# A change to a kernel

A Trainium2 kernel in raw Bass. Each change is traced through the code before it is run; then its result is given, and at the end why.

## The inputs

From the reference program:

~~~python
kernel_name = 'mk_conv_seq_d2_conv_nhwc384_r4_8acd6d'
~~~

The reference program's inputs, by name, type and shape:

~~~text
x: float32 [16, 16, 16, 96]
L0_conv_n1_g: float32 [96]
L0_conv_n1_b: float32 [96]
L0_conv_w_in: float32 [96, 192]
L0_conv_b_in: float32 [192]
L0_conv_k_conv: float32 [3, 3, 1, 192]
L0_conv_on_g: float32 [192]
L0_conv_on_b: float32 [192]
L0_conv_w_out: float32 [192, 96]
L0_conv_b_out: float32 [96]
L0_conv_n2_g: float32 [96]
L0_conv_n2_b: float32 [96]
L0_conv_w1: float32 [96, 384]
L0_conv_b1: float32 [384]
L0_conv_w2: float32 [384, 96]
L0_conv_b2: float32 [96]
L1_conv_norm1_scale: float32 [96]
L1_conv_norm1_bias: float32 [96]
L1_conv_Wu: float32 [96, 96]
L1_conv_bu: float32 [96]
L1_conv_Wg: float32 [96, 96]
L1_conv_bg: float32 [96]
L1_conv_A: float32 [96, 96]
L1_conv_norm2_scale: float32 [96]
L1_conv_norm2_bias: float32 [96]
L1_conv_mlp_w1: float32 [96, 384]
L1_conv_mlp_b1: float32 [384]
L1_conv_mlp_w2: float32 [384, 96]
L1_conv_mlp_b2: float32 [96]
~~~

## The kernel

This version passes the check below. Parts that the changes do not touch are left out, as marked.

~~~python
from contextlib import ExitStack
import concourse.bass as bass
from concourse import mybir
F32 = mybir.dt.float32
F32R = mybir.dt.float32r
ALU = mybir.AluOpType
ACT = mybir.ActivationFunctionType
IMAGES, SIDE, D = 16, 16, 96
INNER, HIDDEN, STEPS = 2 * D, 4 * D, 8
DECAY, GAIN = 0.6, 0.4
P = 128
TOKENS = SIDE * SIDE
TILES = IMAGES // 2
TILE = 2 * TOKENS
CHUNKS = TILE // P
HB = INNER - P
HJ = HIDDEN // P
ROW = SIDE + 1
IMG = ROW * ROW
LEAD = ROW + 1
TAPS = [(dy, dx) for dy in (-1, 0, 1) for dx in (-1, 0, 1)]
EPS0, EPS1 = 1e-5, 1e-6
COLS = (["n1_g", "n1_b", "b_inA", "b_inB"] + [f"kA{t}" for t in range(9)] + [f"kB{t}" for t in range(9)]
# ... lines 24 to 27 left out
def tile_known(t):
    return not isinstance(t, int) or 0 <= t < TILES
def wait(engine, sem, count):
    if not isinstance(count, int) or count > 0:
        engine.wait_ge(sem, count)
def build(nc, x, cols_d, rows_d, w0_d, w1_d, mix_d, ident_d, out):
    x_d = x.rearrange("(t i p) f -> t p i f", i=2, p=P)
    out_d = out.rearrange("(t i p) f -> t p i f", i=2, p=P)
    with ExitStack() as ctx:
        def sb(name, cols, dt=F32, rows=P):
            return ctx.enter_context(nc.sbuf_tensor(name, [rows, cols], dt))
        def sem(name):
            return ctx.enter_context(nc.semaphore(name))
        bank = [ctx.enter_context(nc.psum_tensor(f"bank{b}", [P, 512], F32)) for b in range(8)]
# ... lines 42 to 44 left out
        w1 = sb("w1", 960)
# ... lines 46 to 50 left out
        wi_h, w1_h, m1_h, w3_h = (sb(n, c, F32R) for n, c in (("wi_h", 384), ("w1_h", 384), ("m1_h", 384), ("w3_h", 288)))
        wi_l, w1_l, m1_l, w3_l = (sb(n, c, F32R) for n, c in (("wi_l", 384), ("w1_l", 384), ("m1_l", 384), ("w3_l", 288)))
# ... lines 53 to 57 left out
        B = {n: bias[:, k:k + 1] for k, n in enumerate(
            ["inA", "inB", "b1_0", "b1_1", "b1_2", "m1_0", "m1_1", "m1_2", "u", "u_neg_half", "g_half", "v_half"])}
        def col(name, n=P):
            k = COLS.index(name)
            return cols[0:n, k:k + 1]
# ... lines 63 to 69 left out
        xn1, xn2, xn3, xn4 = (sb(f"xn{k}", CHUNKS * D) for k in (1, 2, 3, 4))
        xc1, xc2, xc3, xc4 = (sb(f"xc{k}", TILE) for k in (1, 2, 3, 4))
        xh1, xh2, xh3, xh4 = (sb(f"xh{k}", TILE, F32R) for k in (1, 2, 3, 4))
        xl1, xl2, xl3, xl4 = (sb(f"xl{k}", TILE, F32R) for k in (1, 2, 3, 4))
        SPAN_A, SPAN_B = LEAD + 2 * IMG + LEAD, LEAD + IMG + LEAD
# ... lines 75 to 78 left out
        mcA, mcB = sb("mcA", TILE), sb("mcB", TOKENS)
        xb, x2, x2b = sb("xb", CHUNKS * D), sb("x2", CHUNKS * D), sb("x2b", CHUNKS * D)
        hid = sb("hid", HJ * TILE)
# ... lines 82 to 95 left out
        block = ctx.enter_context(nc.Block())
        def x_tile(t):
            return x_all[:, bass.ts(t, CHUNKS * D)]
        def run(engine, body, first, steady, after, last):
            for i in range(first, steady):
                body(i)
            with engine.Fori(steady, after) as i:
                body(i)
            for i in range(after, last):
                body(i)
        def run0(engine, body):
            run(engine, body, -2, 2, TILES - 2, TILES + 2)
        def run1(engine, body):
            run(engine, body, -2, 2, TILES - 2, TILES + 2)
        @block.sync
        def _(sp):
            sp.dma_start(x_tile(0).rearrange("p (i f) -> p i f", i=2), x_d[0]).then_inc(s["x_loaded"], 16)
            sp.dma_start(cols[:, :], cols_d).then_inc(s["w0_loaded"], 16)
            sp.dma_start(ident[:, :], ident_d).then_inc(s["w0_loaded"], 16)
            sp.dma_start(w0[:, :], w0_d).then_inc(s["w0_loaded"], 16)
            sp.dma_start(rows[:, :], rows_d.broadcast_to([P, 3 * D])).then_inc(s["w0_loaded"], 16)
            sp.dma_start(mix[:, :].rearrange("p (k n) -> p k n", k=2),
                         mix_d.rearrange("(k p) n -> p k n", p=P)).then_inc(s["w0_loaded"], 16)
            sp.dma_start(w1[:, :], w1_d).then_inc(s["w1_loaded"], 16)
            for t in range(1, TILES):
                sp.wait_ge(s["x_loaded"], 16 * t)
                sp.dma_start(x_tile(t).rearrange("p (i f) -> p i f", i=2), x_d[t]).then_inc(s["x_loaded"], 16)
            with sp.Fori(0, TILES) as t:
                sp.wait_ge(s["y_ready"], t + 1)
                sp.dma_start(out_d[bass.ds(t, 1)].rearrange("t p i f -> (t p) i f"),
                             y[:, :].rearrange("p (i f) -> p i f", i=2)).then_inc(s["y_stored"], 16)
            sp.wait_ge(s["y_stored"], 16 * TILES)
        @block.gpsimd
        def _(pool):
# ... lines 130 to 134 left out
            pool.wait_ge(s["ones_set"], 5)
            def split_low(lo, v, hi):
                return pool.tensor_tensor(lo[0:D, :], v[0:D, :], hi[0:D, :].bitcast(F32), ALU.subtract)
            def inverse_std(rs, mv, eps, step, done):
                pool.tensor_tensor(rs[:, :], mv[:, 1:8:2], eps[:, :], ALU.add).then_inc(step, 1)
                pool.wait_ge(step, done + 1)
                pool.tensor_tensor(rs[:, :], rs[:, :], power[:, :], ALU.pow).then_inc(step, 1)
            def minus_mean(ng, mv, step):
                pool.tensor_tensor(ng[:, :], mv[:, 0:8:2], minus[:, :], ALU.mult).then_inc(step, 1)
            def normalize(xn, v, ng, rs, ready):
                for k in range(CHUNKS):
                    pool.tensor_scalar(xn[:, k * D:(k + 1) * D], v[:, k * D:(k + 1) * D], ng[:, k:k + 1],
                                       rs[:, k:k + 1], ALU.add, ALU.mult).then_inc(ready, 1)
            def add_row(res, v, row, ready):
                pool.tensor_tensor(res[:, :].rearrange("p (k c) -> p k c", c=D),
                                   v.rearrange("p (k c) -> p k c", c=D),
                                   row.unsqueeze(1).broadcast_to([P, CHUNKS, D]), ALU.add).then_inc(ready, 1)
            def body0(i):
                n, f, m, g = i + 2, i + 1, i - 1, i - 2
                if tile_known(g):
                    pool.wait_ge(s["x2_split"], 2 * g + 2)
                    wait(pool, s["hid_psum"], 3 * g)
                    split_low(xl2, xc2, xh2).then_inc(s["x2_lo"], 1)
                if tile_known(f):
                    pool.wait_ge(s["x1_split"], 2 * f + 2)
                    wait(pool, s["p_psum"], 2 * f)
                    split_low(xl1, xc1, xh1).then_inc(s["x1_lo"], 1)
                if tile_known(n):
                    pool.wait_ge(s["mv1_ready"], 4 * n + 4)
                    wait(pool, s["xn1_ready"], 4 * n)
                    minus_mean(ng1, mv1, s["ln1_step"])
                    inverse_std(rs1, mv1, eps0, s["ln1_step"], 4 * n + 1)
                    pool.wait_ge(s["ln1_step"], 4 * n + 3)
                    pool.tensor_tensor(ng1[:, :], ng1[:, :], rs1[:, :], ALU.mult).then_inc(s["ln1_step"], 1)
                if tile_known(m):
                    pool.wait_ge(s["x_loaded"], 16 * m + 16)
                    if isinstance(i, int) and i == 1:
                        pool.wait_ge(s["prep"], PREP_BROW)
                    wait(pool, s["x2_ready"], 4 * m)
                    add_row(xb, x_tile(m), brow[:, :], s["xb_ready"])
                    pool.wait_ge(s["mvm_ready"], 4 * m + 4)
                    inverse_std(rsm, mvm, eps0, s["lnm_step"], 2 * m)
                    pool.wait_ge(s["mv2_ready"], 4 * m + 4)
                    minus_mean(ng2, mv2, s["ln2_step"])
                    inverse_std(rs2, mv2, eps0, s["ln2_step"], 3 * m + 1)
                    wait(pool, s["x3_ready"], m)
                    pool.wait_ge(s["ln2_step"], 3 * m + 3)
                    wait(pool, s["tr2_done"], m)
                    add_row(x2b, x2[:, :], rows[:, D:2 * D], s["x2b_ready"])
                    normalize(xn2, x2, ng2, rs2, s["xn2_ready"])
            run0(pool, body0)
            def body1(i):
                n, f, m = i + 2, i + 1, i - 1
                if tile_known(m):
                    pool.wait_ge(s["mv4_ready"], 4 * m + 4)
                    wait(pool, s["xn4_ready"], 4 * m)
                    inverse_std(rs4, mv4, eps1, s["ln4_step"], 2 * m)
                if tile_known(f):
                    pool.wait_ge(s["x3_split"], 2 * f + 2)
                    wait(pool, s["ugv_psum"], 3 * f)
                    split_low(xl3, xc3, xh3).then_inc(s["x3_lo"], 1)
                if tile_known(m):
                    pool.wait_ge(s["x4_split"], 2 * m + 2)
                    wait(pool, s["hid1_psum"], 3 * m)
                    split_low(xl4, xc4, xh4).then_inc(s["x4_lo"], 1)
                if tile_known(n):
                    pool.wait_ge(s["mv3_ready"], 4 * n + 4)
                    wait(pool, s["xn3_ready"], 4 * n)
                    inverse_std(rs3, mv3, eps1, s["ln3_step"], 2 * n)
                if tile_known(m):
                    wait(pool, s["y_ready"], m)
                    add_row(x4b, x4[:, :], rows[:, 2 * D:3 * D], s["x4b_ready"])
            run1(pool, body1)
        @block.scalar
        def _(act):
            def split_high(xc, xh, src, done):
                act.activation(xc, src, ACT.Copy).then_inc(done, 1)
                act.activation(xh, src, ACT.Copy).then_inc(done, 1)
            def body0(i):
                n, f, m, g = i + 2, i + 1, i - 1, i - 2
                if tile_known(m):
                    for k in range(2):
# ... lines 217 to 219 left out
                        act.activation(local[:, k * 384:(k + 1) * 384], bank[4 + k][:, 0:384],
                                       ACT.Copy).then_inc(s["local_ready"], 1)
                if tile_known(f):
                    act.wait_ge(s["trx_done"], f + 1)
                    wait(act, s["x1_lo"], f)
                    wait(act, s["p_psum"], 2 * f)
                    split_high(xc1[0:D, :].rearrange("c (i p a) -> c i a p", i=2, a=2),
                               xh1[0:D, :].rearrange("c (i p a) -> c i a p", i=2, a=2),
                               bank[0][0:D, :].rearrange("c (i a p) -> c i a p", i=2, a=2), s["x1_split"])
                if tile_known(g):
                    act.wait_ge(s["tr2_done"], g + 1)
                    wait(act, s["x2_lo"], g)
                    wait(act, s["hid_psum"], 3 * g)
                    split_high(xc2[0:D, :], xh2[0:D, :], bank[1][0:D, :], s["x2_split"])
                if tile_known(n):
                    act.wait_ge(s["ln1_step"], 4 * n + 4)
                    act.wait_ge(s["x_loaded"], 16 * n + 16)
                    wait(act, s["trx_done"], n)
                    xt = x_tile(n)
                    for k in range(CHUNKS):
                        act.activation(xn1[:, k * D:(k + 1) * D], xt[:, k * D:(k + 1) * D], ACT.Identity,
                                       bias=ng1[:, k:k + 1], scale=rs1[:, k:k + 1]).then_inc(s["xn1_ready"], 1)
                if tile_known(m):
                    wait(act, s["mtr_done"], m)
                    wait(act, s["mvm_ready"], 4 * m)
                    for a in range(2):
                        act.wait_ge(s["mix_done"], 2 * m + a + 1)
                        act.activation(mixed[:, a * 384:(a + 1) * 384], bank[4 + a][:, 0:384],
                                       ACT.Copy).then_inc(s["mixed_ready"], 1)
                if tile_known(g):
                    wait(act, s["w2_done"], g)
                    for j in range(HJ):
                        act.wait_ge(s["hid_psum"], 3 * g + j + 1)
                        act.activation(hid[:, j * TILE:(j + 1) * TILE], bank[6 + j % 2][:, :], ACT.Gelu,
                                       bias=B[f"b1_{j}"]).then_inc(s["gelu_done"], 1)
                if tile_known(m):
                    act.wait_ge(s["mtr_done"], m + 1)
                    wait(act, s["wout_done"], m)
                    act.activation(mcA[:, :], bank[4][:, :], ACT.Copy).then_inc(s["mc_ready"], 1)
                    act.activation(mcB[:, :], bank[5][:, 0:TOKENS], ACT.Copy).then_inc(s["mc_ready"], 1)
                if tile_known(f):
                    act.wait_ge(s["p_psum"], 2 * f + 2)
                    if isinstance(i, int) and i == -1:
                        act.wait_ge(s["pads_zero"], 4)
                        act.wait_ge(s["prep"], PREP_BIAS0)
                    wait(act, s["conv_step"], 18 * f)
                    inA = pA[:, LEAD:LEAD + 2 * IMG].rearrange("c (i r w) -> c i r w", i=2, w=ROW)
                    act.activation(inA[:, :, 0:SIDE, 0:SIDE],
                                   bank[2][:, :].rearrange("c (i r w) -> c i r w", i=2, w=SIDE),
                                   ACT.Identity, bias=B["inA"]).then_inc(s["p_ready"], 1)
                    inB = pB[:, LEAD:LEAD + IMG].rearrange("c (r w) -> c r w", w=ROW)
                    act.activation(inB[:, 0:SIDE, 0:SIDE],
                                   bank[3][:, 0:TOKENS].rearrange("c (r w) -> c r w", w=SIDE),
                                   ACT.Identity, bias=B["inB"]).then_inc(s["p_ready"], 1)
            run0(act, body0)
            def body1(i):
                f, c, m = i + 1, i, i - 1
                def seed(k):
                    wait(act, s["q_ready"], 8 * c + k if k >= 2 else 8 * c)
                    act.activation(bank[k % 2][0:D, :], vh[0:D, :], ACT.Copy).then_inc(s["seeded"], 1)
                def gelu(j):
                    act.wait_ge(s["hid1_psum"], 3 * m + j + 1)
                    act.activation(hid1[:, j * TILE:(j + 1) * TILE], bank[6 + j % 2][:, :],
                                   ACT.Gelu_apprx_tanh, bias=B[f"m1_{j}"]).then_inc(s["gelu1_done"], 1)
                if tile_known(c):
                    wait(act, s["h8_ready"], c)
                    if isinstance(i, int) and i == 0:
                        act.wait_ge(s["bits_set"], 2)
                    act.wait_ge(s["ugv_psum"], 3 * c + 1)
                    act.activation(th[0:D, :], bank[3][0:D, :], ACT.Tanh, bias=B["g_half"][0:D],
                                   scale=0.5).then_inc(s["ugv_ready"], 1)
                    act.wait_ge(s["ugv_psum"], 3 * c + 2)
                    act.activation(nu[0:D, :], bank[4][0:D, :], ACT.Identity, bias=B["u_neg_half"][0:D],
                                   scale=-0.5).then_inc(s["ugv_ready"], 1)
                    act.wait_ge(s["ugv_psum"], 3 * c + 3)
                    act.activation(vh[0:D, :], bank[5][0:D, :], ACT.Identity,
                                   bias=B["v_half"][0:D]).then_inc(s["ugv_ready"], 1)
                    act.wait_ge(s["ugv_ready"], 3 * c + 3)
                    seed(0)
                    seed(1)
                if tile_known(f):
                    act.wait_ge(s["tr3_done"], f + 1)
                    wait(act, s["x3_lo"], f)
                    wait(act, s["ugv_psum"], 3 * f)
                    split_high(xc3[0:D, :], xh3[0:D, :], bank[2][0:D, :], s["x3_split"])
                if tile_known(c):
                    seed(2)
                if tile_known(m):
                    act.wait_ge(s["tr4_done"], m + 1)
                    wait(act, s["x4_lo"], m)
                    wait(act, s["hid1_psum"], 3 * m)
                    split_high(xc4[0:D, :], xh4[0:D, :], bank[2][0:D, :], s["x4_split"])
                if tile_known(c):
                    seed(3)
                    seed(4)
                    seed(5)
                if tile_known(m):
                    wait(act, s["m2_done"], m)
                    gelu(0)
                if tile_known(c):
                    seed(6)
                if tile_known(m):
                    gelu(1)
                    gelu(2)
            run1(act, body1)
        @block.vector
        def _(dve):
            def stats(st, mv, chunk, step, ready, t, between=lambda: None):
                for k in range(CHUNKS):
                    dve.bn_stats(st[:, 6 * k:6 * k + 6], chunk(k)).then_inc(step, 1)
                dve.wait_ge(step, 4 * t + 4)
                between()
                for k in range(CHUNKS):
                    dve.bn_aggr(mv[:, 2 * k:2 * k + 2], st[:, 6 * k:6 * k + 6]).then_inc(ready, 1)
            count = [0]
            def prep(instruction):
                count[0] += 1
                instruction.then_inc(s["prep"], 1)
                return count[0]
            def split_weight(v, hi, lo, width, done):
                dve.wait_ge(s["prep"], done)
                high = prep(dve.tensor_copy(hi[0:D, 0:width], v[0:D, 0:width]))
                dve.wait_ge(s["prep"], high)
                return prep(dve.tensor_tensor(lo[0:D, 0:width], v[0:D, 0:width],
                                              hi[0:D, 0:width].bitcast(F32), ALU.subtract))
            def w0s(name, n=P):
                return w0[0:n, W0[name][0]:W0[name][1]]
            def w1s(name, n=P):
                return w1[0:n, W1[name][0]:W1[name][1]]
            def scaled(res, v, factor, scale2=None):
                return prep(dve.tensor_scalar(res, v, factor, scale2, ALU.mult, ALU.bypass if scale2 is None else ALU.mult))
            def setup0():
                dve.wait_ge(s["w0_loaded"], 80)
                dve.wait_ge(s["ones_set"], 1)
                scaled(onbA[:, :], ones[:, :], col("on_bA"))
                scaled(onbB[:, :], ones[:, :], col("on_bB"))
                scaled(woA_f[:, :], w0s("w_outA"), col("on_gA"))
                done = scaled(woB_f[:, :], w0s("w_outB"), col("on_gB"))
                assert done == PREP_WOUT
                done = scaled(wi_f[0:D, :], w0s("w_in", D), col("n1_g", D))
                done = split_weight(wi_f, wi_h, wi_l, 384, done)
                assert done == PREP_WIN
                dve.wait_ge(s["prep_psum"], 1)
                for k, name in enumerate(("inA", "inB", "b1_0", "b1_1", "b1_2")):
                    done = prep(dve.tensor_tensor(B[name], bank[0][:, k:k + 1],
                                                  col({"inA": "b_inA", "inB": "b_inB"}.get(name, name)), ALU.add))
                assert done == PREP_BIAS0
                dve.wait_ge(s["prep_psum"], 2)
                done = prep(dve.tensor_tensor(brow[:, :], bank[1][:, 0:D], rows[:, 0:D], ALU.add))
                assert done == PREP_BROW
                dve.wait_ge(s["prep_psum"], 3)
                dve.wait_ge(s["pads_zero"], 4)
                for res, v, lo, hi in ((woA, woA_f, 0, P), (woB0, woB_f, 0, HB), (woB1, woB_f, HB, P)):
                    done = prep(dve.scalar_tensor_tensor(out=res[lo:hi, :], in0=bank[2][lo:hi, 0:D],
                                                         scalar=-1.0 / INNER, in1=v[lo:hi, :],
                                                         op0=ALU.mult, op1=ALU.add))
                assert done == PREP_WOC
                done = scaled(w1_f[0:D, :], w0s("w1", D), col("n2_g", D))
                done = split_weight(w1_f, w1_h, w1_l, 384, done)
                assert done == PREP_W1
# ... lines 380 to 404 left out
            def body0(i):
                n, c, m, g = i + 2, i, i - 1, i - 2
                def tap(k):
                    if not tile_known(c):
                        return
                    dy, dx = TAPS[k]
                    at = LEAD + dy * ROW + dx
                    srcA = pA[:, at:at + (2 * SIDE + 1) * ROW].rearrange("c (r w) -> c r w", w=ROW)[:, :, 0:SIDE]
                    srcB = pB[:, at:at + SIDE * ROW].rearrange("c (r w) -> c r w", w=ROW)[:, :, 0:SIDE]
                    for grp, (acc, src, kc) in enumerate(((cA, srcA, col(f"kA{k}")), (cB, srcB, col(f"kB{k}")))):
                        acc = acc[:, :].rearrange("c (r w) -> c r w", w=SIDE)
                        if k == 0:
                            dve.wait_ge(s["p_ready"], 2 * c + 1 + grp)
                            dve.tensor_scalar(acc, src, kc, None, ALU.mult).then_inc(s["conv_step"], 1)
                        else:
                            dve.wait_ge(s["conv_step"], 18 * c + 2 * k - 1 + grp)
                            dve.scalar_tensor_tensor(out=acc, in0=src, scalar=kc, in1=acc,
                                                     op0=ALU.mult, op1=ALU.add).then_inc(s["conv_step"], 1)
                if tile_known(c):
                    wait(dve, s["ltr_done"], 2 * c)
                if tile_known(n):
                    dve.wait_ge(s["x_loaded"], 16 * n + 16)
                    wait(dve, s["ln1_step"], 4 * n)
                    xt = x_tile(n)
                    stats(st1, mv1, lambda k: xt[:, k * D:(k + 1) * D], s["bn1_step"], s["mv1_ready"], n,
                          between=lambda: tap(0))
                else:
                    tap(0)
                for k in range(1, 4):
                    tap(k)
                if tile_known(m):
                    dve.wait_ge(s["mixed_ready"], 2 * m + 2)
                    wait(dve, s["lnm_step"], 2 * m)
                    stats(stm, mvm, lambda k: mixed[:, (k % 2) * 384 + (k // 2) * INNER:(k % 2) * 384 + (k // 2 + 1) * INNER],
                          s["bnm_step"], s["mvm_ready"], m, between=lambda: tap(4))
                else:
                    tap(4)
                for k in range(5, 7):
                    tap(k)
                if tile_known(g):
                    dve.wait_ge(s["x2b_ready"], g + 1)
                    dve.wait_ge(s["w2_done"], g + 1)
                    dve.tensor_tensor(x_tile(g), bank[0][:, 0:384], x2b[:, :], ALU.add).then_inc(s["x3_ready"], 1)
                tap(7)
                if tile_known(m):
                    dve.wait_ge(s["xb_ready"], m + 1)
                    dve.wait_ge(s["lnm_step"], 2 * m + 2)
                    wait(dve, s["xn2_ready"], 4 * m)
                    wait(dve, s["x2b_ready"], m)
                    dve.wait_ge(s["wout_done"], m + 1)
                    for k in range(CHUNKS):
                        dve.scalar_tensor_tensor(out=x2[:, k * D:(k + 1) * D], in0=bank[1][:, k * D:(k + 1) * D],
                                                 scalar=rsm[:, k:k + 1], in1=xb[:, k * D:(k + 1) * D],
                                                 op0=ALU.mult, op1=ALU.add).then_inc(s["x2_ready"], 1)
                    wait(dve, s["ln2_step"], 3 * m)
                    dve.wait_ge(s["x2_ready"], 4 * m + 4)
                    stats(st2, mv2, lambda k: x2[:, k * D:(k + 1) * D], s["bn2_step"], s["mv2_ready"], m,
                          between=lambda: tap(8))
                else:
                    tap(8)
            body0(-2)
            setup0()
            body0(-1)
            setup1()
            run(dve, body0, 0, 2, TILES - 2, TILES + 2)
            def body1(i):
                n, c, m, g = i + 2, i, i - 1, i - 2
                def step(k):
                    if tile_known(c):
                        dve.wait_ge(s["step_done"], 7 * c + k + 1)
                        dve.scalar_tensor_tensor(out=q[0:D, :], in0=th[0:D, :], scalar=1.0, in1=bank[k % 2][0:D, :],
                                                 op0=ALU.add, op1=ALU.mult).then_inc(s["q_ready"], 1)
                def normalize(xn, v, mv, rs, ready):
                    for k in range(CHUNKS):
                        dve.tensor_scalar(xn[:, k * D:(k + 1) * D], v[:, k * D:(k + 1) * D],
                                          mv[:, 2 * k:2 * k + 1], rs[:, k:k + 1],
                                          ALU.subtract, ALU.mult).then_inc(ready, 1)
                if tile_known(c):
                    dve.wait_ge(s["ugv_ready"], 3 * c + 2)
                    dve.scalar_tensor_tensor(out=q[0:D, :], in0=th[0:D, :], scalar=1.0, in1=nu[0:D, :],
                                             op0=ALU.add, op1=ALU.mult).then_inc(s["q_ready"], 1)
                if tile_known(m):
                    dve.wait_ge(s["trh_done"], m + 1)
                    wait(dve, s["xn4_ready"], 4 * m)
                    wait(dve, s["x4b_ready"], m)
                    dve.tensor_tensor(x4[:, :], bank[2][:, 0:384], x_tile(m), ALU.add).then_inc(s["x4_ready"], 1)
                    wait(dve, s["ln4_step"], 2 * m)
                    dve.wait_ge(s["x4_ready"], m + 1)
                    stats(st4, mv4, lambda k: x4[:, k * D:(k + 1) * D], s["bn4_step"], s["mv4_ready"], m,
                          between=lambda: step(0))
                else:
                    step(0)
                if tile_known(n):
                    dve.wait_ge(s["x3_ready"], n + 1)
                    wait(dve, s["ln3_step"], 2 * n)
                    wait(dve, s["xn3_ready"], 4 * n)
                    xt = x_tile(n)
                    stats(st3, mv3, lambda k: xt[:, k * D:(k + 1) * D], s["bn3_step"], s["mv3_ready"], n,
                          between=lambda: step(1))
                else:
                    step(1)
                if tile_known(m):
                    dve.wait_ge(s["ln4_step"], 2 * m + 2)
                    wait(dve, s["tr4_done"], m)
                    normalize(xn4, x4, mv4, rs4, s["xn4_ready"])
                if tile_known(g):
                    dve.wait_ge(s["x4b_ready"], g + 1)
                    wait(dve, s["y_stored"], 16 * g)
                    dve.wait_ge(s["m2_done"], g + 1)
                    dve.tensor_tensor(y[:, :], bank[7][:, 0:384], x4b[:, :], ALU.add).then_inc(s["y_ready"], 1)
                for k in range(2, 6):
                    step(k)
                if tile_known(n):
                    dve.wait_ge(s["ln3_step"], 2 * n + 2)
                    wait(dve, s["tr3_done"], n)
                    normalize(xn3, xt, mv3, rs3, s["xn3_ready"])
                step(6)
                if tile_known(c):
                    wait(dve, s["trh_done"], c)
                    dve.wait_ge(s["q_ready"], 8 * c + 8)
                    dve.scalar_tensor_tensor(out=h8[0:D, :], in0=nu[0:D, :], scalar=-2.0, in1=q[0:D, :],
                                             op0=ALU.mult, op1=ALU.add).then_inc(s["h8_ready"], 1)
            run1(dve, body1)
        @block.tensor
        def _(pe):
            def wc0(name, lo=0, hi=None, n=P):
                a, b = W0[name]
                return w0[0:n, a + lo:b if hi is None else a + hi]
            def wc1(name, lo=0, hi=None, n=P):
                a, b = W1[name]
                return w1[0:n, a + lo:b if hi is None else a + hi]
            def setup0():
                pe.wait_ge(s["w0_loaded"], 80)
                pe.matmul(bank[0][:, 0:1], wc0("w_in", 0, 128, D), col("n1_b", D), start=True, stop=True)
                pe.matmul(bank[0][:, 1:2], wc0("w_in", 128, 256, D), col("n1_b", D), start=True, stop=False)
                pe.matmul(bank[0][:, 1:2], wc0("w_in", 256, 384, D), col("n1_b", D), start=False, stop=True)
                for j in range(HJ):
                    last = pe.matmul(bank[0][:, 2 + j:3 + j], wc0("w1", j * P, (j + 1) * P, D), col("n2_b", D),
                                     start=True, stop=True)
                last.then_inc(s["prep_psum"], 1)
                pe.wait_ge(s["prep"], PREP_WOUT)
                pe.matmul(bank[1][:, 0:D], onbA[:, :], wc0("w_outA"), start=True, stop=False)
                pe.matmul(bank[1][:, 0:D], onbB[0:HB, :], wc0("w_outB", n=HB), start=False, stop=True)\
                  .then_inc(s["prep_psum"], 1)
                pe.matmul(bank[2][:, 0:D], ones[:, :], woA_f[:, :], start=True, stop=False)
                pe.matmul(bank[2][:, 0:D], ones[0:HB, :], woB_f[0:HB, :], start=False, stop=True)\
                  .then_inc(s["prep_psum"], 1)
            def setup1():
                pe.wait_ge(s["w1_loaded"], 16)
                pe.transpose(bank[4][0:D, 0:D], wc1("Wu", n=D), ident[0:D, 0:D]).then_inc(s["prep_psum"], 1)
                pe.matmul(bank[6][0:D, 0:1], wc1("Wu", n=D), col("c3", D), start=True, stop=True)
                pe.matmul(bank[6][0:D, 1:2], wc1("Wg", n=D), col("c3", D), start=True, stop=True)
                for j in range(HJ):
                    last = pe.matmul(bank[6][:, 2 + j:3 + j], wc1("m1", j * P, (j + 1) * P, D), col("c4", D),
                                     start=True, stop=True)
                last.then_inc(s["prep_psum"], 1)
                pe.wait_ge(s["prep"], PREP_WUT)
                pe.matmul(bank[5][0:D, 0:D], wuT[0:D, :], a_i[0:D, :], start=True, stop=True).then_inc(s["prep_psum"], 1)
                pe.wait_ge(s["prep"], PREP_BU)
                pe.matmul(bank[7][0:D, 0:1], a_i[0:D, :], B["u"][0:D], start=True, stop=True).then_inc(s["prep_psum"], 1)
            def transposes(dst, src, done):
                for k in range(CHUNKS):
                    last = pe.transpose(dst[0:D, k * P:(k + 1) * P], src[:, k * D:(k + 1) * D], ident[:, :])
                last.then_inc(done, 1)
            def three_passes(dst, wh, wl, xh, xl, first=True, last=True):
                pe.matmul(dst, wh, xh, start=first, stop=False)
                pe.matmul(dst, wh, xl, start=False, stop=False)
                return pe.matmul(dst, wl, xh, start=False, stop=last)
            def body0(i):
                f, m, g = i + 1, i - 1, i - 2
                if isinstance(i, int) and i == 1:
                    pe.wait_ge(s["prep"], PREP_ALL)
                if tile_known(m):
                    pe.wait_ge(s["conv_step"], 18 * m + 18)
                    wait(pe, s["mc_ready"], 2 * m)
                    for k in range(2):
                        for part, src in enumerate((cA[:, k * P:(k + 1) * P], cB[:, k * P:(k + 1) * P],
                                                    cA[:, 272 + k * P:272 + (k + 1) * P])):
                            last = pe.transpose(bank[4 + k][:, part * P:(part + 1) * P], src, ident[:, :])
                        last.then_inc(s["ltr_done"], 1)
                if tile_known(f):
                    pe.wait_ge(s["xn1_ready"], 4 * f + 4)
                    wait(pe, s["x3_ready"], f - 3)
                    if isinstance(i, int) and i == -1:
                        pe.wait_ge(s["prep"], PREP_BIAS0)
                    transposes(bank[0], xn1, s["trx_done"])
                if tile_known(g):
                    pe.wait_ge(s["xn2_ready"], 4 * g + 4)
                    pe.wait_ge(s["x2_ready"], 4 * g + 4)
                    transposes(bank[1], xn2, s["tr2_done"])
                if tile_known(m):
                    pe.wait_ge(s["local_ready"], 2 * m + 2)
                    for a in range(2):
                        for k in range(2):
                            last = pe.matmul(bank[4 + a][:, 0:384],
                                             mix[:, k * TOKENS + a * P:k * TOKENS + (a + 1) * P],
                                             local[:, k * 384:(k + 1) * 384], start=(k == 0), stop=(k == 1))
                        last.then_inc(s["mix_done"], 1)
                if tile_known(f):
                    pe.wait_ge(s["x1_lo"], f + 1)
                    pe.wait_ge(s["x1_split"], 2 * f + 2)
                    if isinstance(i, int) and i == -1:
                        pe.wait_ge(s["prep"], PREP_WOC)
                    wait(pe, s["p_ready"], 2 * f)
                    three_passes(bank[2][:, :], wi_h[0:D, 0:P], wi_l[0:D, 0:P], xh1[0:D, :], xl1[0:D, :])\
                        .then_inc(s["p_psum"], 1)
                    for im in range(2):
                        w = slice(P * (im + 1), P * (im + 2))
                        x_ = slice(TOKENS * im, TOKENS * (im + 1))
                        last = three_passes(bank[3][:, 0:TOKENS], wi_h[0:D, w], wi_l[0:D, w], xh1[0:D, x_],
                                            xl1[0:D, x_], first=(im == 0), last=(im == 1))
                    last.then_inc(s["p_psum"], 1)
                if tile_known(g):
                    pe.wait_ge(s["x2_lo"], g + 1)
                    pe.wait_ge(s["x2_split"], 2 * g + 2)
                    for j in range(HJ):
                        wait(pe, s["gelu_done"], 3 * g + max(j - 1, 0))
                        w = slice(P * j, P * (j + 1))
                        three_passes(bank[6 + j % 2][:, :], w1_h[0:D, w], w1_l[0:D, w], xh2[0:D, :], xl2[0:D, :])\
                            .then_inc(s["hid_psum"], 1)
                if tile_known(m):
                    pe.wait_ge(s["mixed_ready"], 2 * m + 2)
                    for im in range(2):
                        for a in range(2):
                            src = mixed[:, a * 384 + 2 * P * im:a * 384 + 2 * P * im + P]
                            k = 2 * im + a
                            pe.transpose(bank[4][:, k * P:(k + 1) * P], src, ident[:, :])
                    for a in range(2):
                        last = pe.transpose(bank[5][:, a * P:(a + 1) * P], mixed[:, a * 384 + P:a * 384 + 2 * P],
                                            ident[:, :])
                    last.then_inc(s["mtr_done"], 1)
                if tile_known(g):
                    pe.wait_ge(s["gelu_done"], 3 * g + 3)
                    if tile_known(f):
                        pe.wait_ge(s["x1_split"], 2 * f + 2)
                    for k in range(CHUNKS):
                        for j in range(HJ):
                            last = pe.matmul(bank[0][:, k * D:(k + 1) * D],
                                             hid[:, j * TILE + k * P:j * TILE + (k + 1) * P],
                                             wc0("w2", j * D, (j + 1) * D), start=(j == 0), stop=(j == HJ - 1))
                    last.then_inc(s["w2_done"], 1)
                if tile_known(m):
                    pe.wait_ge(s["mc_ready"], 2 * m + 2)
                    wait(pe, s["x2_split"], 2 * m)
                    for k in range(CHUNKS):
                        im, a = k // 2, k % 2
                        pe.matmul(bank[1][:, k * D:(k + 1) * D], mcA[:, k * P:(k + 1) * P], woA[:, :],
                                  start=True, stop=False)
                        last = pe.matmul(bank[1][:, k * D:(k + 1) * D], mcB[:, a * P:(a + 1) * P],
                                         (woB0, woB1)[im][:, :], start=False, stop=True)
                    last.then_inc(s["wout_done"], 1)
            setup0()
            body0(-2)
            body0(-1)
            setup1()
            run(pe, body0, 0, 2, TILES - 2, TILES + 2)
            pe.wait_ge(s["x3_ready"], TILES)
            for b in range(2):
                pe.matmul(bank[b][0:D, :], a_half[0:D, :], xc1[0:D, :], start=True, stop=True)\
                  .then_inc(s["bits_set"], 1)
            def body1(i):
                f, c, m, g = i + 1, i, i - 1, i - 2
                def step(k):
                    if tile_known(c):
                        pe.wait_ge(s["seeded"], 7 * c + k + 1)
                        pe.wait_ge(s["q_ready"], 8 * c + k + 1)
                        pe.matmul(bank[k % 2][0:D, :], a_half[0:D, :], q[0:D, :], start=False, stop=True,
                                  skip_group_check=True).then_inc(s["step_done"], 1)
                if tile_known(m):
                    pe.wait_ge(s["h8_ready"], m + 1)
                    wait(pe, s["x4_split"], 2 * m)
                    for k in range(CHUNKS):
                        last = pe.transpose(bank[2][:, k * D:(k + 1) * D], h8[0:D, k * P:(k + 1) * P],
                                            ident[0:D, 0:D])
                    last.then_inc(s["trh_done"], 1)
                step(0)
                if tile_known(g):
                    pe.wait_ge(s["gelu1_done"], 3 * g + 3)
                    for k in range(CHUNKS):
                        for j in range(HJ):
                            last = pe.matmul(bank[7][:, k * D:(k + 1) * D],
                                             hid1[:, j * TILE + k * P:j * TILE + (k + 1) * P],
                                             wc1("m2", j * D, (j + 1) * D), start=(j == 0), stop=(j == HJ - 1))
                    last.then_inc(s["m2_done"], 1)
                def ugv(k):
                    if tile_known(f):
                        if k == 0:
                            pe.wait_ge(s["x3_lo"], f + 1)
                            pe.wait_ge(s["x3_split"], 2 * f + 2)
                            wait(pe, s["ugv_ready"], 3 * f)
                        w = slice((1, 0, 2)[k] * D, ((1, 0, 2)[k] + 1) * D)
                        three_passes(bank[3 + k][0:D, :], w3_h[0:D, w], w3_l[0:D, w], xh3[0:D, :], xl3[0:D, :])\
                            .then_inc(s["ugv_psum"], 1)
                def m1(j):
                    if tile_known(m):
                        if j == 0:
                            pe.wait_ge(s["x4_lo"], m + 1)
                            pe.wait_ge(s["x4_split"], 2 * m + 2)
                        wait(pe, s["gelu1_done"], 3 * m + max(j - 1, 0))
                        if j == 1:
                            wait(pe, s["y_ready"], m)
                        w = slice(P * j, P * (j + 1))
                        three_passes(bank[6 + j % 2][:, :], m1_h[0:D, w], m1_l[0:D, w], xh4[0:D, :], xl4[0:D, :])\
                            .then_inc(s["hid1_psum"], 1)
                if tile_known(f):
# ... lines 710 to 731 left out
PREP_WOUT = 4
PREP_WIN = 7
PREP_BIAS0 = 12
PREP_BROW = 13
PREP_WOC = 16
PREP_W1 = 19
PREP_WUT = 22
PREP_BU = 23
PREP_ALL = 37
VECTORS = {
# ... lines 742 to 744 left out
def kernel(**inputs):
# ... lines 746 to 750 left out
    def put(name, v):
        cols[:len(v), COLS.index(name)] = v
    def put_inner(name, v):
        k = {"k": lambda g: name.replace("?", g)}["k"]
        put(k("A"), v[:P])
        put(k("B"), np.concatenate([v[P:], v[P:]]))
# ... lines 757 to 776 left out
    w1 = np.zeros((P, 960), np.float32)
# ... lines 778 to 790 left out
    args = [nc.dram_tensor(f"in_{n}", v.shape, F32, kind="ExternalInput").ap() for n, v in arrays.items()]
    out = nc.dram_tensor("out", (IMAGES * P, 2 * D), F32, kind="ExternalOutput").ap()
# ... lines 793 to 796 left out
~~~

## The check

Each version is built for the chip and then run in the instruction-level simulator with its race detector on. The run must end, and the outputs must be finite and agree with the reference within bounds. A version can fail by a data race, a semaphore race, a deadlock, NaN or inf, wrong values, a read of memory that it has not written, or a refusal by the build. The simulator fills memory that was never written with NaN and refuses most reads of bytes that still belong to an earlier tile.

## Change 1, to the kernel above

~~~diff
--- before.py
+++ after.py
@@ -151,14 +151,6 @@
                                    row.unsqueeze(1).broadcast_to([P, CHUNKS, D]), ALU.add).then_inc(ready, 1)
             def body0(i):
                 n, f, m, g = i + 2, i + 1, i - 1, i - 2
-                if tile_known(g):
-                    pool.wait_ge(s["x2_split"], 2 * g + 2)
-                    wait(pool, s["hid_psum"], 3 * g)
-                    split_low(xl2, xc2, xh2).then_inc(s["x2_lo"], 1)
-                if tile_known(f):
-                    pool.wait_ge(s["x1_split"], 2 * f + 2)
-                    wait(pool, s["p_psum"], 2 * f)
-                    split_low(xl1, xc1, xh1).then_inc(s["x1_lo"], 1)
                 if tile_known(n):
                     pool.wait_ge(s["mv1_ready"], 4 * n + 4)
                     wait(pool, s["xn1_ready"], 4 * n)
@@ -166,12 +158,21 @@
                     inverse_std(rs1, mv1, eps0, s["ln1_step"], 4 * n + 1)
                     pool.wait_ge(s["ln1_step"], 4 * n + 3)
                     pool.tensor_tensor(ng1[:, :], ng1[:, :], rs1[:, :], ALU.mult).then_inc(s["ln1_step"], 1)
+                if tile_known(f):
+                    pool.wait_ge(s["x1_split"], 2 * f + 2)
+                    wait(pool, s["p_psum"], 2 * f)
+                    split_low(xl1, xc1, xh1).then_inc(s["x1_lo"], 1)
                 if tile_known(m):
                     pool.wait_ge(s["x_loaded"], 16 * m + 16)
                     if isinstance(i, int) and i == 1:
                         pool.wait_ge(s["prep"], PREP_BROW)
                     wait(pool, s["x2_ready"], 4 * m)
                     add_row(xb, x_tile(m), brow[:, :], s["xb_ready"])
+                if tile_known(g):
+                    pool.wait_ge(s["x2_split"], 2 * g + 2)
+                    wait(pool, s["hid_psum"], 3 * g)
+                    split_low(xl2, xc2, xh2).then_inc(s["x2_lo"], 1)
+                if tile_known(m):
                     pool.wait_ge(s["mvm_ready"], 4 * m + 4)
                     inverse_std(rsm, mvm, eps0, s["lnm_step"], 2 * m)
                     pool.wait_ge(s["mv2_ready"], 4 * m + 4)
@@ -226,11 +227,6 @@
                     split_high(xc1[0:D, :].rearrange("c (i p a) -> c i a p", i=2, a=2),
                                xh1[0:D, :].rearrange("c (i p a) -> c i a p", i=2, a=2),
                                bank[0][0:D, :].rearrange("c (i a p) -> c i a p", i=2, a=2), s["x1_split"])
-                if tile_known(g):
-                    act.wait_ge(s["tr2_done"], g + 1)
-                    wait(act, s["x2_lo"], g)
-                    wait(act, s["hid_psum"], 3 * g)
-                    split_high(xc2[0:D, :], xh2[0:D, :], bank[1][0:D, :], s["x2_split"])
                 if tile_known(n):
                     act.wait_ge(s["ln1_step"], 4 * n + 4)
                     act.wait_ge(s["x_loaded"], 16 * n + 16)
@@ -247,16 +243,21 @@
                         act.activation(mixed[:, a * 384:(a + 1) * 384], bank[4 + a][:, 0:384],
                                        ACT.Copy).then_inc(s["mixed_ready"], 1)
                 if tile_known(g):
+                    act.wait_ge(s["tr2_done"], g + 1)
+                    wait(act, s["x2_lo"], g)
+                    wait(act, s["hid_psum"], 3 * g)
+                    split_high(xc2[0:D, :], xh2[0:D, :], bank[1][0:D, :], s["x2_split"])
+                if tile_known(m):
+                    act.wait_ge(s["mtr_done"], m + 1)
+                    wait(act, s["wout_done"], m)
+                    act.activation(mcA[:, :], bank[4][:, :], ACT.Copy).then_inc(s["mc_ready"], 1)
+                    act.activation(mcB[:, :], bank[5][:, 0:TOKENS], ACT.Copy).then_inc(s["mc_ready"], 1)
+                if tile_known(g):
                     wait(act, s["w2_done"], g)
                     for j in range(HJ):
                         act.wait_ge(s["hid_psum"], 3 * g + j + 1)
                         act.activation(hid[:, j * TILE:(j + 1) * TILE], bank[6 + j % 2][:, :], ACT.Gelu,
                                        bias=B[f"b1_{j}"]).then_inc(s["gelu_done"], 1)
-                if tile_known(m):
-                    act.wait_ge(s["mtr_done"], m + 1)
-                    wait(act, s["wout_done"], m)
-                    act.activation(mcA[:, :], bank[4][:, :], ACT.Copy).then_inc(s["mc_ready"], 1)
-                    act.activation(mcB[:, :], bank[5][:, 0:TOKENS], ACT.Copy).then_inc(s["mc_ready"], 1)
                 if tile_known(f):
                     act.wait_ge(s["p_psum"], 2 * f + 2)
                     if isinstance(i, int) and i == -1:
@@ -271,6 +272,7 @@
                     act.activation(inB[:, 0:SIDE, 0:SIDE],
                                    bank[3][:, 0:TOKENS].rearrange("c (r w) -> c r w", w=SIDE),
                                    ACT.Identity, bias=B["inB"]).then_inc(s["p_ready"], 1)
+            act.preload_act_table(ACT.Gelu)
             run0(act, body0)
             def body1(i):
                 f, c, m = i + 1, i, i - 1
@@ -321,6 +323,7 @@
                 if tile_known(m):
                     gelu(1)
                     gelu(2)
+            act.preload_act_table(ACT.Gelu_apprx_tanh)
             run1(act, body1)
         @block.vector
         def _(dve):
@@ -441,10 +444,6 @@
                     tap(4)
                 for k in range(5, 7):
                     tap(k)
-                if tile_known(g):
-                    dve.wait_ge(s["x2b_ready"], g + 1)
-                    dve.wait_ge(s["w2_done"], g + 1)
-                    dve.tensor_tensor(x_tile(g), bank[0][:, 0:384], x2b[:, :], ALU.add).then_inc(s["x3_ready"], 1)
                 tap(7)
                 if tile_known(m):
                     dve.wait_ge(s["xb_ready"], m + 1)
@@ -462,6 +461,10 @@
                           between=lambda: tap(8))
                 else:
                     tap(8)
+                if tile_known(g):
+                    dve.wait_ge(s["x2b_ready"], g + 1)
+                    dve.wait_ge(s["w2_done"], g + 1)
+                    dve.tensor_tensor(x_tile(g), bank[0][:, 0:384], x2b[:, :], ALU.add).then_inc(s["x3_ready"], 1)
             body0(-2)
             setup0()
             body0(-1)
@@ -574,6 +577,15 @@
                 f, m, g = i + 1, i - 1, i - 2
                 if isinstance(i, int) and i == 1:
                     pe.wait_ge(s["prep"], PREP_ALL)
+                def w1(j):
+                    if tile_known(g):
+                        if j == 0:
+                            pe.wait_ge(s["x2_lo"], g + 1)
+                            pe.wait_ge(s["x2_split"], 2 * g + 2)
+                        wait(pe, s["gelu_done"], 3 * g + max(j - 1, 0))
+                        w = slice(P * j, P * (j + 1))
+                        three_passes(bank[6 + j % 2][:, :], w1_h[0:D, w], w1_l[0:D, w], xh2[0:D, :], xl2[0:D, :])\
+                            .then_inc(s["hid_psum"], 1)
                 if tile_known(m):
                     pe.wait_ge(s["conv_step"], 18 * m + 18)
                     wait(pe, s["mc_ready"], 2 * m)
@@ -588,10 +600,6 @@
                     if isinstance(i, int) and i == -1:
                         pe.wait_ge(s["prep"], PREP_BIAS0)
                     transposes(bank[0], xn1, s["trx_done"])
-                if tile_known(g):
-                    pe.wait_ge(s["xn2_ready"], 4 * g + 4)
-                    pe.wait_ge(s["x2_ready"], 4 * g + 4)
-                    transposes(bank[1], xn2, s["tr2_done"])
                 if tile_known(m):
                     pe.wait_ge(s["local_ready"], 2 * m + 2)
                     for a in range(2):
@@ -600,6 +608,10 @@
                                              mix[:, k * TOKENS + a * P:k * TOKENS + (a + 1) * P],
                                              local[:, k * 384:(k + 1) * 384], start=(k == 0), stop=(k == 1))
                         last.then_inc(s["mix_done"], 1)
+                if tile_known(g):
+                    pe.wait_ge(s["xn2_ready"], 4 * g + 4)
+                    pe.wait_ge(s["x2_ready"], 4 * g + 4)
+                    transposes(bank[1], xn2, s["tr2_done"])
                 if tile_known(f):
                     pe.wait_ge(s["x1_lo"], f + 1)
                     pe.wait_ge(s["x1_split"], 2 * f + 2)
@@ -614,14 +626,6 @@
                         last = three_passes(bank[3][:, 0:TOKENS], wi_h[0:D, w], wi_l[0:D, w], xh1[0:D, x_],
                                             xl1[0:D, x_], first=(im == 0), last=(im == 1))
                     last.then_inc(s["p_psum"], 1)
-                if tile_known(g):
-                    pe.wait_ge(s["x2_lo"], g + 1)
-                    pe.wait_ge(s["x2_split"], 2 * g + 2)
-                    for j in range(HJ):
-                        wait(pe, s["gelu_done"], 3 * g + max(j - 1, 0))
-                        w = slice(P * j, P * (j + 1))
-                        three_passes(bank[6 + j % 2][:, :], w1_h[0:D, w], w1_l[0:D, w], xh2[0:D, :], xl2[0:D, :])\
-                            .then_inc(s["hid_psum"], 1)
                 if tile_known(m):
                     pe.wait_ge(s["mixed_ready"], 2 * m + 2)
                     for im in range(2):
@@ -633,16 +637,7 @@
                         last = pe.transpose(bank[5][:, a * P:(a + 1) * P], mixed[:, a * 384 + P:a * 384 + 2 * P],
                                             ident[:, :])
                     last.then_inc(s["mtr_done"], 1)
-                if tile_known(g):
-                    pe.wait_ge(s["gelu_done"], 3 * g + 3)
-                    if tile_known(f):
-                        pe.wait_ge(s["x1_split"], 2 * f + 2)
-                    for k in range(CHUNKS):
-                        for j in range(HJ):
-                            last = pe.matmul(bank[0][:, k * D:(k + 1) * D],
-                                             hid[:, j * TILE + k * P:j * TILE + (k + 1) * P],
-                                             wc0("w2", j * D, (j + 1) * D), start=(j == 0), stop=(j == HJ - 1))
-                    last.then_inc(s["w2_done"], 1)
+                w1(0)
                 if tile_known(m):
                     pe.wait_ge(s["mc_ready"], 2 * m + 2)
                     wait(pe, s["x2_split"], 2 * m)
@@ -653,6 +648,19 @@
                         last = pe.matmul(bank[1][:, k * D:(k + 1) * D], mcB[:, a * P:(a + 1) * P],
                                          (woB0, woB1)[im][:, :], start=False, stop=True)
                     last.then_inc(s["wout_done"], 1)
+                w1(1)
+                w1(2)
+                if tile_known(g):
+                    if tile_known(f):
+                        pe.wait_ge(s["x1_split"], 2 * f + 2)
+                    for j in range(HJ):
+                        pe.wait_ge(s["gelu_done"], 3 * g + j + 1)
+                        for k in range(CHUNKS):
+                            last = pe.matmul(bank[0][:, k * D:(k + 1) * D],
+                                             hid[:, j * TILE + k * P:j * TILE + (k + 1) * P],
+                                             wc0("w2", j * D, (j + 1) * D), start=(j == 0 and k == 0),
+                                             stop=(j == HJ - 1), skip_group_check=True)
+                    last.then_inc(s["w2_done"], 1)
             setup0()
             body0(-2)
             body0(-1)
@@ -679,12 +687,13 @@
                     last.then_inc(s["trh_done"], 1)
                 step(0)
                 if tile_known(g):
-                    pe.wait_ge(s["gelu1_done"], 3 * g + 3)
-                    for k in range(CHUNKS):
-                        for j in range(HJ):
+                    for j in range(HJ):
+                        pe.wait_ge(s["gelu1_done"], 3 * g + j + 1)
+                        for k in range(CHUNKS):
                             last = pe.matmul(bank[7][:, k * D:(k + 1) * D],
                                              hid1[:, j * TILE + k * P:j * TILE + (k + 1) * P],
-                                             wc1("m2", j * D, (j + 1) * D), start=(j == 0), stop=(j == HJ - 1))
+                                             wc1("m2", j * D, (j + 1) * D), start=(j == 0 and k == 0),
+                                             stop=(j == HJ - 1), skip_group_check=True)
                     last.then_inc(s["m2_done"], 1)
                 def ugv(k):
                     if tile_known(f):
~~~

### Trace

1. The diff, in order.
   - Pool `body0`: order becomes n (`ng1`, `rs1`), f (`xl1`), `xb`, g (`xl2`), then the rest of m.
   - ACT `body0`: the g split (`bank[1]` to `xc2`, `xh2`) moves behind `mixed`. The `mcA`/`mcB` copies (`bank[4]`, `bank[5]`) move ahead of the Gelus.
   - ACT: two `preload_act_table` calls.
   - DVE `body0`: the `x3_ready` add (`bank[0]`, `x2b`, `x_tile(g)`) moves to the end.
   - PE `body0`: new local `w1(j)` (banks 6/7). `tr2` goes behind the mix. Order is `mtr`, `w1(0)`, `wout`, `w1(1)`, `w1(2)`, then w2 into `bank[0]` with j outermost, one start, and a wait per j.
   - PE `body1`: m2 into `bank[7]` gets the same j-outer form, and its first wait drops from `3 * g + 3` to `3 * g + 1`.

2. Name `w1`. The function is local to PE's `body0`. `wc1` closes over the tensor `w1` from `build`, so it still finds the tensor. `w1_h` and `w1_l` are separate names. No clash.

3. Does the moved order deadlock in a middle trip, i=4 (n=6, f=5, c=4, m=3, g=2)?
   - DVE needs `ltr_done` 8. PE's first block supplies it from `conv_step` 72 and `mc_ready` 6, both from trip 3. DVE then gives `mv1_ready` 28 after tap 0, whose `p_ready` comes from trip 3.
   - Pool does ln1(6). PE `trx`(5) needs `x3_ready` 2, the end of DVE trip 3. ACT splits x1, pool gives `x1_lo` 6.
   - PE mixes, does `tr2`(2) and `p_psum`. ACT does `mixed`, then x2 split. Pool does `xb` (`x2_ready` 12, trip 3), then `x2_lo` 3.
   - PE does `mtr`, `w1(0)`. ACT does mc. PE does `wout`(3), `w1(1)`. Gelu 0 lets `w1(2)` go (`gelu_done` 7), then w2.
   - DVE does x2(3) from `wout_done` 4 and `lnm_step` 8, tap 8, then x3(2). Pool's `x3_ready` 3 before `x2b`(3) is met, and ACT's `conv_step` 90 is met by tap 8.
   
   Every wait has an earlier source.

4. First trips. At i=-1 pool now waits for `mv1_ready` 8 before `x1_lo` 1. DVE reaches that after `setup0`, which needs `prep_psum` 3, supplied by PE's own `setup0` ahead of any `x1_lo` wait. At i=0, `mv1_ready` 12 sits behind tap 0, which needs `p_ready` from ACT i=-1, which needs `p_psum` 2 from PE i=-1. That chain ends at `x1_lo` 1, already given. `setup1` is partly left out on the DVE side; its PE side comes after `body0(-1)`, as before. At i=8 and 9 blocks only drop out.

5. `bank[0]` reuse: can w2 overwrite what the late x3 add has yet to read? With f known, `trx` waits for `x3_ready` f-3, equal to g. At i=7 f=8 is unknown and g=5, so that wait is gone. PE still waits for `xn2_ready` 24, and pool writes xn2(5) only past `wait(pool, s["x3_ready"], m)` with m=5, so x3(4) has completed. At i=8, xn2(6) similarly stands behind `x3_ready` 6. The ACT readers are covered by `x1_split` 2f+2. Ordered.

6. `bank[1]`: `tr2`(g) waits for `x2_ready` 4g+4. `wout`(m) waits for `x2_split` 2m, both of tile g's reads. The x2 add waits for `wout_done` m+1. `x2b` and `xl2` keep their waits: `x3_ready` m, `hid_psum` 3g. `rsm` is rewritten only after `x2_ready` 4m, awaited at `xb` in the same trip.

7. Accumulation with one start. The four column groups of 96 share `bank[0]` across 128 partitions. By the Trainium skill's PSUM page a first matmul clears the bits of the whole 2 KiB bank in the quadrants written, and later ones overwrite where the bit is clear. So k=0, j=0 clears, k=1..3 at j=0 overwrite, and j=1, 2 add. The sums are right, in `bank[7]` too.

8. w2's earlier start in `body0`: it writes `bank[0]`, while the Gelus read banks 6 and 7. Its operand `hid` j is awaited by `gelu_done` 3g+j+1. Starting before Gelu 1 and 2 finish harms nothing there.

9. Is the same true of m2 in `body1`? Its destination is `bank[7]`. `m1(1)` writes `bank[6 + j % 2]`, which is `bank[7]` for j=1, and `gelu(1)` reads that whole bank. The old `gelu1_done` 3g+3 covered that read. The new first wait, 3g+1, shows only `gelu(0)`.

10. Does another wait cover it while c is known? At i=4, `step(0)` precedes m2 and waits for `seeded` 7·4+1=29. ACT's `seed(0)` of trip 4 stands in its queue behind `gelu(1)` and `gelu(2)` of trip 3, tile g=2. The Trainium skill describes ScalarE's queue as strict FIFO, so the middle trips look covered through that seed.

11. Last trips. At i=8, c=8 is unknown, so `step(0)` emits nothing. PE waits for `h8_ready` 8, whose chain goes back to `seed(6)` in ACT trip 7. That seed is queued before `gelu(1)` of tile 6, so it says nothing of that read. m2(6) then waits for `gelu1_done` 19, only `gelu(0)`.
    At i=9, m and c are both unknown and g=7. m2(7) waits for `gelu1_done` 22. In trip 8 `m1(2)` also waited for 3·7+1=22. So when `gelu(0)` of tile 7 ends, ACT may begin `gelu(1)` on `bank[7]`, while PE does three passes into `bank[6]` and proceeds to m2(7), whose first matmul writes `bank[7][:, 0:96]`. Nothing printed makes it wait for 23.

12. Could the left-out part of `body1` close this? Lines after `if tile_known(f):` are partly left out. At i=9 the f, c and m blocks are all off. `m1` itself never waits above 3m+1, and `y_ready` 7 at `m1(1)` concerns tile 6. DVE's y add for tile 7 itself waits for `m2_done` 8. The printed waits leave the read and the write unordered.

13. What the overlap means: PE writes and ScalarE reads one bank in the same quadrants. The Trainium skill's PSUM page calls for guarding by bank × quadrant, and such overlap is a collision. Even without simultaneous cycles, `start` data could replace hid1 columns 0:96 before the Gelu reads them.

14. Table preloads: they write no tile. Copy and Identity appear in every set by the Trainium skill; whether the call builds cannot be traced from the printed lines, and no fault rests on it.

15. Weighing: the reordering of `body0` closes everywhere, with `xn2_ready` as the tightest line. The fault is in `body1`: m2's early start on `bank[7]` against `gelu(1)`, unordered at i=8 and i=9. Wrong values would only follow from that overlap, so a reported data race is the expected first failure.

Verdict before the run: it fails with a data race (chance of passing: 6 in 100).

### Result

The version failed with a data race.

~~~text
PsumBankConflict: PSUM bank conflict (core 0): PE WRITE(bank7) and the earlier Activation READ(bank7) both use PSUM bank 7, partitions 0-31, and nothing orders them: the earlier instruction is Activation instruction #282 and engine PE is only synchronized with Activation instructions through #281.
Prior Instruction I-946 : ACT Activation wait:S[hid1_psum]>=20 out=[dt.float32@hid1_set+512:[[1536, 128], [1, 512]]] in=[dt.float32@bank7_set:[[512, 128], [1, 512]], dt.float32@bias_set+6:[[16, 128], [1, 1]], 1, 0] func=ActivationFunctionType.Gelu_apprx_tanh  update:S[gelu1_done]++1
Current Instruction I-2831 :  PE Matmult wait:S[gelu1_done]>=19 out=[dt.float32@bank7_set:[[512, 128], [1, 96]]] in=[dt.float32@w1_set+672:[[960, 128], [1, 96]], dt.float32@hid1_set:[[1536, 128], [1, 128]]] start_tensor_calc=True stop_tensor_calc=False tile_size=(128, 128) tile_position=(0, 0) 
~~~

## Trying a fix

Steps 9 and 11 found it: at i=8 m2(6) waits for `gelu1_done` 19, whereas the read of `bank[7]` by `gelu(1)`, waiting for `hid1_psum` 20, is Activation #282; PE is synchronized through #281. The first write needs 3g+2; the printed body0 w2 has no such overlap.

~~~diff
--- before.py
+++ after.py
@@ -689,5 +689,5 @@
                 if tile_known(g):
                     for j in range(HJ):
-                        pe.wait_ge(s["gelu1_done"], 3 * g + j + 1)
+                        pe.wait_ge(s["gelu1_done"], 3 * g + max(j + 1, 2))
                         for k in range(CHUNKS):
                             last = pe.matmul(bank[7][:, k * D:(k + 1) * D],
~~~

The waits become 3g+2, 3g+2 and 3g+3, so m2 first writes `bank[7]` after `gelu(1)` has read it and still starts before `gelu(2)` ends. The old form awaited 3g+3 at this point, so no new deadlock arises. The one-start accumulation stays. The message came at i=8, so body0 had run; only the last trips and the comparison of values remain as a small risk. Chance of passing: 93 in 100.

The patched version passed the check.

The run confirms that a first wait of 3g+2 suffices in the simulator; a chip was not tried. The patch cures the fault and gives up only a start of m2 between `gelu(0)` and `gelu(1)`. The forecast's "still starts before `gelu(2)` ends" can hold only at i=8 and 9: while c is known, `step(0)` waits for a seed queued behind `gelu(2)`.

## Why change 1 failed

What protected these lines before the change was the count 3g+3: meant for the operand `hid1`, it also covered the Gelu's read of the destination bank. The rule that decides the case is in the message and in the Trainium skill's PSUM page: two engines on one bank and quadrant need an order. That page says a real overlap raises a collision error and corrupts reads, so a run on a chip could go wrong too.

The trace in hindsight. The forecast was right. Steps 9 to 11 decided it: the dropped guard of `bank[7]`, the cover by `seed(0)` in middle trips, and its loss at i=8.

The failing run already settles that the build accepted the `preload_act_table` calls, left open in step 14. The patched version's pass, with the `body0` reorder and the single start kept, supports steps 3 to 8 in the simulator. The gap of step 11 at i=9 was not reached in the failing run; the patched version's 3·7+2=23 closes it. Steps 4 and 12 touch left-out lines without resting the fault on them.

To carry over. When one wait for a whole group is split into a wait per operand, check what else the old count guarded, here a read of the destination's PSUM bank, and check the drain trips where conditional blocks take their waits away.
